# Four-layer routed attention and feed-forward network over four batches

A Trainium2 kernel in raw Bass, and a series of changes to it. Each change is traced through the code, then its result is given.

Five engine blocks run a hand-synchronised four-layer network, each looping over `NB` = 4 batches. SP loads the constants and weights once, then per batch loads `x`, the context tensors and twelve streamed weight chunks, and stores `x` to `out`. PE writes matmuls into eight PSUM banks, and ACT, DVE and Pool do activations, reductions and elementwise work in SBUF, where layers reuse areas such as `even`. `PLAN` gives each PSUM tile a bank and an index on it: `full` adds to `psum_filled`, `taken` adds to `psum_taken`, and `room`, `got` and `in_sbuf` wait for counts taken from that index. At the end of a batch SP clears the semaphores from `first` to `last` and releases the engines through `go`.

## The inputs

The reference program's inputs, by name, type and shape:

~~~text
x: float32 [4, 512, 256]
ctx_1024: float32 [4, 512, 256]
L0_xattn_wq: float32 [256, 256]
L0_xattn_bq: float32 [256]
L0_xattn_wk: float32 [256, 256]
L0_xattn_bk: float32 [256]
L0_xattn_wv: float32 [256, 256]
L0_xattn_bv: float32 [256]
L0_xattn_wo: float32 [256, 256]
L0_xattn_bo: float32 [256]
L0_ffn_routing_token: float32 [256]
L0_ffn_light_gamma: float32 [256]
L0_ffn_light_w1: float32 [256, 128]
L0_ffn_light_b1: float32 [128]
L0_ffn_light_w2: float32 [128, 256]
L0_ffn_light_b2: float32 [256]
L0_ffn_heavy_gamma: float32 [256]
L0_ffn_heavy_w1: float32 [256, 1024]
L0_ffn_heavy_b1: float32 [1024]
L0_ffn_heavy_w2: float32 [1024, 256]
L0_ffn_heavy_b2: float32 [256]
L1_xattn_W_reduce: float32 [256, 256]
L1_xattn_b_reduce: float32 [256]
L1_ffn_Wr: float32 [256, 8]
L1_ffn_router_bias: float32 [8]
L1_ffn_Wg: float32 [4, 256, 128]
L1_ffn_Wu: float32 [4, 256, 128]
L1_ffn_Wd: float32 [4, 128, 256]
L1_ffn_conv_w: float32 [4, 1, 256]
L1_ffn_conv_b: float32 [256]
L2_xattn_Wq: float32 [256, 256]
L2_xattn_Wk: float32 [256, 256]
L2_xattn_Wv: float32 [256, 256]
L2_xattn_Wp: float32 [256, 256]
L2_xattn_focusing_factor: float32 []
L2_ffn_router_w: float32 [256, 8]
L2_ffn_gate_w: float32 [8, 256, 256]
L2_ffn_up_w: float32 [8, 256, 256]
L2_ffn_down_w: float32 [8, 256, 256]
L2_ffn_shared_gate_w: float32 [256, 512]
L2_ffn_shared_up_w: float32 [256, 512]
L2_ffn_shared_down_w: float32 [512, 256]
L3_xattn_Wk1: float32 [256, 256]
L3_xattn_Wq1: float32 [256, 256]
L3_xattn_Wv1: float32 [256, 256]
L3_xattn_Wk2: float32 [256, 256]
L3_xattn_Wq2: float32 [256, 256]
L3_xattn_Wv2: float32 [256, 256]
L3_xattn_W1: float32 [256, 256]
L3_xattn_b1: float32 [256]
L3_xattn_W2: float32 [256, 256]
L3_xattn_b2: float32 [256]
L3_xattn_gamma: float32 [256]
L3_xattn_beta: float32 [256]
L3_ffn_w_gate: int32 [768, 256]
L3_ffn_w_up: int32 [768, 256]
L3_ffn_w_down: int32 [256, 768]
~~~

## The kernel

This version passes the check below. Parts that the changes do not touch are left out, as marked.

~~~python
from contextlib import ExitStack
import concourse.bass as bass
from concourse import mybir
F32 = mybir.dt.float32
BF16 = mybir.dt.bfloat16
I32 = mybir.dt.int32
ALU = mybir.AluOpType
ACT = mybir.ActivationFunctionType
AX_X = mybir.AxisListType.X
P = 128
NB, S, D = 4, 512, 256
NT = S // P
NH, DK = 16, 16
HG = 4
NG = NH // HG
BIG = 3.0e38
K_EFF = 256 * 9.0 / 8.0
TOP_HEAVY = 256
ROUNDS, ITERS = 4, 12
KEYW = 192
KEYPAD = 640
WIN = (512, 256, 288, 288)
WOFF = (0, 512, 768, 1056)
NSLOT = 2
CHUNK = 2048
WEIGHTS = [("wq", 1024), ("wk", 1024), ("wv", 512), ("wo", 512),
# ... lines 27 to 31 left out
WGROUPS = [("wq", "wo"), ("lw1", "lw2"), ("wred", "l1d"), ("w2q", "l2r"), ("k1", "f2")]
COLS = [("bq", 4), ("bk", 4), ("lgam", 2), ("hgam", 2), ("lb1", 1), ("hb1", 8), ("bred", 2),
        ("convw", 8), ("b1", 2), ("focus", 1)]
ROWS = [("bv", 256), ("bo", 256), ("lb2", 256), ("hb2", 256), ("convb", 256), ("b2", 256),
        ("gamma", 256), ("beta", 256), ("rt", 256), ("rbias", 8)]
CONST = [("rope", 512), ("fold", 128), ("ident", 128), ("gmask", 256), ("bmask", 136)]
CONSTB = [("identb", 128), ("mask0", 1344), ("band", 4 * KEYW), ("causal", 128), ("lt", 896), ("ge", 896)]
def offsets(table):
    at, out = 0, {}
    for name, n in table:
        out[name] = (at, n)
        at += n
    return out, at
def tiles_of_unit(u):
    qt = u // NG
    if qt == 0:
        return [(j,) for j in range(HG)]
    return ([None] if qt >= 2 else []) + [(0, 1), (2, 3)]
PT_TILES = [(u, heads) for u in range(NT * NG) for heads in tiles_of_unit(u)]
def psum_plan():
    out = []
    def use(key, bank):
        out.append((key, bank))
    def pair(name, banks):
        for i, bank in enumerate(banks):
            use((name, i), bank)
# ... lines 58 to 162 left out
def plan_o(use, n):
    u = PT_TILES[n][0]
    if u % NG == 0 and (n == 0 or PT_TILES[n - 1][0] != u):
        use(("O", u // NG), 7)
PLAN = psum_plan()
LN_INDEX = {0: 0, 1: 1, 2: 2, 3: 3, 4: 4, 5: 5, 6: 6, "6a": 7, "6b": 8, "6c": 9, 7: 10}
def network(nc, x_in, ctxT_in, ctxs_in, ctx0_in, w_in, stream_in, wint_in, cols_in, rows_in, const_in, constb_in, out):
    stack = ExitStack()
    with stack:
        def sb(name, shape, dt=F32):
            return stack.enter_context(nc.sbuf_tensor(name, shape, dt))
        def sem(name):
            return stack.enter_context(nc.semaphore(name))
# ... lines 176 to 188 left out
        def W(name, k=2):
            at, n = woff[name]
            return weights[:, at:at + n].rearrange("p (k n) -> p k n", k=k)
        def col(name, i=0):
            return cols[:, coff[name][0] + i:coff[name][0] + i + 1]
        def row(name, n=1):
            at, w = roff[name]
            r = rows[:, at:at + w]
            return r if n == 1 else r.unsqueeze(1).broadcast_to([P, n, w])
        def K(name):
            at, n = koff[name]
            return const[:, at:at + n]
        def KB(name):
            at, n = boff[name]
            return constb[:, at:at + n]
# ... lines 204 to 210 left out
        EVEN, ODD = 12288, 7168
# ... lines 212 to 214 left out
        def sm(n, shape=None):
            a = small[:, at_small[0]:at_small[0] + n]
            at_small[0] += n
            assert at_small[0] <= 512
            return a if shape is None else a.rearrange("p (a b) -> p a b", a=shape)
        class Area:
            def __init__(self, t, size):
                self.t, self.size, self.at = t, size, 0
            def take(self, n):
                a = self.t[:, self.at:self.at + n]
                self.at += n
                assert self.at <= self.size, self.at
                return a
        def v3(ap, a):
            return ap.rearrange("p (a b) -> p a b", a=a)
# ... lines 230 to 277 left out
        OT = probs[:, 0, 0:2]
        ctx0 = Ot[:, 0:2, 0:P]
        ar = Area(even, EVEN)
        kr1 = v3(ar.take(2 * KEYPAD), 2)
        P1 = v3(ar.take(NT * KEYW), NT)
        PT1 = v3(ar.take(NT * 256), NT)
        ar = Area(even, EVEN)
        V2 = ar.take(NT * 2 * 132).rearrange("p (t c n) -> p t c n", t=NT, c=2)
        fa = v3(ar.take(NT * D), NT)
        fb = v3(ar.take(NT * D), NT)
        yin = ar.take(NT * NH * 19).rearrange("p (t h n) -> p t h n", t=NT, h=NH)
        yout = ar.take(NT * NH * 19).rearrange("p (t h n) -> p t h n", t=NT, h=NH)
        ym = ar.take(2 * NT * D).rearrange("p (w t n) -> p w t n", w=2, t=NT)
        top8 = ar.take(NT * NH * 8).rearrange("p (t h n) -> p t h n", t=NT, h=NH)
        kvm = v3(ar.take(2 * 136), 2)
        qsT = v3(ar.take(2 * S), 2)
        y4 = v3(ar.take(NT * D), NT)
        yT4 = v3(ar.take(2 * S), 2)
        zr = v3(ar.take(16), 2)
        ar = Area(even, EVEN)
        K6 = [v3(ar.take(2 * S), 2) for _ in range(2)]
        V6 = [v3(ar.take(NT * D), NT) for _ in range(2)]
# ... lines 300 to 330 left out
        ps = stack.enter_context(nc.psum_tensor("ps", [P, 8, 512], F32))
        w_loaded = [sem(f"w_loaded{i}") for i in range(len(WGROUPS))]
        wint_loaded = sem("wint_loaded")
        const_loaded = sem("const_loaded")
        setup_done = sem("setup_done")
        setup_step = sem("setup_step")
        go = sem("go")
        passed = sem("passed")
        first = sem("batch_done")
        batch_done = first
        psum_filled = [sem(f"psum_filled{i}") for i in range(8)]
        psum_taken = [sem(f"psum_taken{i}") for i in range(8)]
        x_loaded = sem("x_loaded")
        ctx_loaded = sem("ctx_loaded")
        chunk_loaded = [sem(f"chunk_loaded{i}") for i in range(NSLOT)]
        out_stored = sem("out_stored")
        ln_stats = sem("ln_stats")
        ln_rstd = sem("ln_rstd")
        xn_ready = sem("xn_ready")
        x_biased = sem("x_biased")
        max_ready = sem("max_ready")
        global_ready = sem("global_ready")
        scol_ready = sem("scol_ready")
        rms_sum = sem("rms_sum")
        rms_ready = sem("rms_ready")
        xr_ready = sem("xr_ready")
        lse_max = sem("lse_max")
        ln_ready = sem("ln_ready")
        ce_ready = sem("ce_ready")
        ev_ready = sem("ev_ready")
        rowsum_ready = sem("rowsum_ready")
        total_ready = sem("total_ready")
        kcol_ready = sem("kcol_ready")
        score_ready = sem("score_ready")
        keypad_ready = sem("keypad_ready")
        max1_ready = sem("max1_ready")
        router_exp = sem("router_exp")
        cw_ready = sem("cw_ready")
        extra_ready = sem("extra_ready")
        conv_ready = sem("conv_ready")
        silu_ready = sem("silu_ready")
        ones_ready = sem("ones_ready")
        abs_ready = sem("abs_ready")
        log_ready = sem("log_ready")
        focus_in = sem("focus_in")
        focus_exp = sem("focus_exp")
        sparse_ready = sem("sparse_ready")
        affine_ready = sem("affine_ready")
        max6_ready = sem("max6_ready")
        h6_ready = sem("h6_ready")
        dve_step = sem("dve_step")
        act_step = sem("act_step")
        pool_step = sem("pool_step")
        last = pool_step
        def bank(key):
            return PLAN[key][0]
        def psb(key):
            return ps[:, PLAN[key][0], :]
        def got(eng, key):
            eng.wait_ge(psum_filled[PLAN[key][0]], PLAN[key][1] + 1)
            return psb(key)
        def in_sbuf(eng, key):
            eng.wait_ge(psum_taken[PLAN[key][0]], PLAN[key][1] + 1)
        def meet(eng, b):
            eng.drain().then_inc(batch_done, 1)
            eng.wait_ge(go, b + 1)
            eng.sem_inc(passed, 1)
        block = stack.enter_context(nc.Block())
        @block.sync
        def _(sp):
            sp.dma_start(cols[:, :], cols_in).then_inc(const_loaded, 16)
            sp.dma_start(rows[:, :], rows_in).then_inc(const_loaded, 16)
            sp.dma_start(const[:, :], const_in).then_inc(const_loaded, 16)
            sp.dma_start(constb[:, :], constb_in).then_inc(const_loaded, 16)
            for i, (a, z) in enumerate(WGROUPS):
                lo, hi = woff[a][0], woff[z][0] + woff[z][1]
                sp.dma_start(weights[:, lo:hi], w_in[:, lo:hi]).then_inc(w_loaded[i], 16)
            sp.dma_start(wint[:, :], wint_in).then_inc(wint_loaded, 16)
            with sp.Fori(0, NB) as b:
                sp.dma_start(x[:, :, :].rearrange("p t d -> p (t d)"),
                             x_in[bass.ds(b * P, P), :]).then_inc(x_loaded, 16)
                sp.dma_start(ctxT[:, :, :].rearrange("p t d -> p (t d)"),
                             ctxT_in[bass.ds(b * P, P), :]).then_inc(ctx_loaded, 16)
                sp.dma_start(ctxs[:, :, :].rearrange("p t d -> p (t d)"),
                             ctxs_in[bass.ds(b * P, P), :]).then_inc(ctx_loaded, 16)
                for k in range(2):
                    sp.dma_start(ctx0[:, k, :], ctx0_in[bass.ds(b * P, P), k * P:(k + 1) * P]).then_inc(ctx_loaded, 16)
                for c in range(12):
                    if c >= NSLOT:
                        got(sp, ("yh", 1) if c < 4 else ("Y5", c - 4, 1))
                    n = CHUNK if c < 2 else 1536
                    sp.dma_start(stream[:, c % NSLOT, 0:n],
                                 stream_in[c * P:(c + 1) * P, 0:n]).then_inc(chunk_loaded[c % NSLOT], 16)
                for i in range(2):
                    in_sbuf(sp, ("Y7", i))
                    sp.dma_start(out[bass.ds(b * P, P), i * 512:(i + 1) * 512],
                                 x[:, 2 * i:2 * i + 2, :].rearrange("p t d -> p (t d)")).then_inc(out_stored, 16)
                sp.wait_ge(out_stored, 32)
                sp.wait_ge(batch_done, 4)
                sp.sem_clear(range(first.num, last.num + 1))
                sp.drain().then_inc(go, 1)
        @block.gpsimd
        def _(pool):
            g = nc.gpsimd
            g.memset(eps6, 1e-6).then_inc(setup_step, 1)
            g.memset(mhalf, -0.5).then_inc(setup_step, 1)
            g.memset(onesk[:, :], 1.0 / K_EFF).then_inc(setup_step, 1)
            g.memset(cw.rearrange("p t e -> p (t e)"), 1.0).then_inc(setup_step, 1)
            g.memset(tb.rearrange("p t e -> p (t e)"), BIG).then_inc(setup_step, 1)
            pool.wait_ge(setup_step, 5)
            pool.drain().then_inc(setup_done, 1)
            pool.wait_ge(wint_loaded, 16)
            g.tensor_scalar(wl3, wint[:, :], 1.0 / 127.0, None, ALU.mult).then_inc(setup_done, 1)
            pool.wait_ge(const_loaded, 64)
            pool.wait_ge(setup_done, 2)
            with pool.Fori(0, NB) as b:
                n = [0]
                def link(ins):
                    n[0] += 1
                    ins.then_inc(pool_step, 1)
                    pool.wait_ge(pool_step, n[0])
                def rstd_of(idx, eps):
                    pool.wait_ge(ln_stats, idx + 1)
                    link(g.tensor_scalar(var, mv[:, :, 1], eps, None, ALU.add))
                    g.tensor_tensor(rstd, var, mhalf, ALU.pow).then_inc(ln_rstd, 1)
                def add_row(idx, name):
                    pool.wait_ge(xn_ready, NT * (idx + 1))
                    g.tensor_tensor(x[:, :, :], x[:, :, :], row(name, NT), ALU.add).then_inc(x_biased, 1)
                rstd_of(0, 1e-5)
# ... lines 460 to 466 left out
                add_row(1, "lb2")
                pool.wait_ge(rms_sum, 1)
                link(g.tensor_scalar(ss, ss, 1e-24, None, ALU.max))
                link(g.tensor_tensor(rmsr, ss, mhalf, ALU.pow))
# ... lines 471 to 475 left out
                add_row(3, "convb")
                pool.wait_ge(x_biased, 3)
                pool.wait_ge(cw_ready, 1)
                link(g.tensor_tensor(c46, cw[:, :, 4], cw[:, :, 6], ALU.add))
                for t in range(NT):
# ... lines 481 to 483 left out
                    g.tensor_tensor(extra[:, t, :], pa3, x[:, t, :], ALU.add).then_inc(extra_ready, 1)
                    pool.wait_ge(extra_ready, t + 1)
                g.memset(V2[:, :, :, 128:129], 1.0).then_inc(ones_ready, 1)
                g.memset(yin[:, :, :, 16:19], 1.0).then_inc(ones_ready, 1)
                rstd_of(4, 1e-5)
                rstd_of(5, 1e-5)
                rstd_of(6, 1e-5)
                rstd_of(7, 1e-3)
                pool.wait_ge(xn_ready, NT * 8)
                link(g.tensor_tensor(n1, n1, row("gamma", NT), ALU.mult))
                g.tensor_tensor(n1, n1, row("beta", NT), ALU.add).then_inc(affine_ready, 1)
                rstd_of(8, 1e-3)
                pool.wait_ge(xn_ready, NT * 9)
                link(g.tensor_tensor(n2, n2, row("gamma", NT), ALU.mult))
                g.tensor_tensor(n2, n2, row("beta", NT), ALU.add).then_inc(affine_ready, 1)
# ... lines 499 to 501 left out
                rstd_of(9, 1e-3)
                pool.wait_ge(xn_ready, NT * 10)
                link(g.tensor_tensor(n1, n1, row("gamma", NT), ALU.mult))
                g.tensor_tensor(n1, n1, row("beta", NT), ALU.add).then_inc(affine_ready, 1)
# ... lines 506 to 508 left out
        def _(pe):
            T = nc.tensor
            ident = K("ident")
            identb = KB("identb")
            pe.wait_ge(setup_done, 1)
            pe.wait_ge(const_loaded, 64)
            def room(key):
                if PLAN[key][1]:
                    pe.wait_ge(psum_taken[PLAN[key][0]], PLAN[key][1])
                return psb(key)
            def full(ins, key):
                ins.then_inc(psum_filled[bank(key)], 1)
            def mm(out_, lhs, rhs, ks, start=True, stop=True):
                ks = list(ks)
                for k in ks:
                    ins = T.matmul(out_, lhs(k), rhs(k), start=start and k == ks[0], stop=stop and k == ks[-1])
                return ins
            def tok(t):
                return slice(t * P, (t + 1) * P)
# ... lines 528 to 535 left out
            def transposed(name, src):
                for h in range(2):
                    o = room((name, h))
                    for t in range(NT):
                        ins = T.transpose(o[:, tok(t)], src(t, h), ident)
                    full(ins, (name, h))
            def token_major(key_of, act_T, w, n=D):
                for i in range(2):
                    o = room(key_of(i))
                    for t in (2 * i, 2 * i + 1):
                        ins = mm(o[:, (t % 2) * D:(t % 2) * D + n], lambda k: act_T[:, k, tok(t)],
                                 lambda k: w[:, k, 0:n], range(2))
                    full(ins, key_of(i))
            def chan_major(key, w, c, act_T):
                full(mm(room(key), lambda k: w[:, k, c:c + P], lambda k: act_T[:, k, :], range(2)), key)
            with pe.Fori(0, NB) as b:
# ... lines 552 to 647 left out
                def heavy_w(m):
                    c = stream[:, m // 4, :]
                    return c[:, 0:1024].rearrange("p (k n) -> p k n", k=2), c[:, 1024:2048].rearrange("p (m n) -> p m n", m=4)
                def branches():
# ... lines 652 to 671 left out
                    for i in range(2):
                        o = room(("yh", i))
                        for t in (2 * i, 2 * i + 1):
                            for m in range(8):
                                ins = T.matmul(o[:, (t % 2) * D:(t % 2 + 1) * D], hH[:, m, tok(t)],
                                               heavy_w(m)[1][:, m % 4, :], start=(m == 0), stop=(m == 7))
                                if t % 2 and m == 7:
                                    full(ins, ("yh", i))
                                yield
                work = branches()
                room("chain")
                done = 0
                share = (8, 8, 20, 16)
                for r in range(ROUNDS):
                    for i in range(ITERS):
                        n = r * ITERS + i
                        pe.wait_ge(rowsum_ready, n + 1)
                        ins = T.matmul(psb("chain")[:, n:n + 1], onesk[:, :], rs[:, n % 2:n % 2 + 1],
                                       start=True, stop=True)
                        if n == ROUNDS * ITERS - 1:
                            full(ins, "chain")
                        else:
                            ins.then_inc(total_ready, 1)
                        for _ in range((i + 1) * share[r] // ITERS - i * share[r] // ITERS):
                            next(work)
                for _ in work:
                    raise AssertionError
                pe.wait_ge(w_loaded[2], 16)
                xT_key = 2
                for h in range(2):
                    chan_major(("KT1", h), W("wred"), h * P, ctxT)
                xT(2)
# ... lines 704 to 706 left out
                for t in range(NT):
                    o = room(("S1", t))[:, 0:KEYW]
                    mm(o, lambda k: xnT[:, k, tok(t)], lambda k: kr1[:, k, t * P:t * P + KEYW], range(2), stop=False)
                    full(T.matmul(o, identb, KB("band")[:, t * KEYW:(t + 1) * KEYW], start=False, stop=True), ("S1", t))
                for t in range(NT):
                    in_sbuf(pe, ("S1", t))
# ... lines 713 to 723 left out
                def router(s, w):
                    key = f"RT{s}"
                    o = room(key)
                    for t in range(NT):
                        ins = mm(o[:, t * 8:t * 8 + 8], lambda k: xnT[:, k, tok(t)], lambda k: w[:, k, :], range(2))
                    full(ins, key)
# ... lines 730 to 762 left out
                token_major(lambda i: ("q4", i), xnT, W("w2q"))
                pe.wait_ge(sparse_ready, 1)
                pe.wait_ge(ones_ready, 2)
                in_sbuf(pe, ("v4", 0))
                in_sbuf(pe, ("v4", 1))
                for c in range(2):
# ... lines 769 to 772 left out
                    full(ins, ("KV4", c))
                pe.wait_ge(sparse_ready, 2)
                transposed("QT4", lambda t, h: ym[:, 1, t, h * P:(h + 1) * P])
                for key in (("KV4", 0), ("KV4", 1), ("QT4", 0), ("QT4", 1)):
# ... lines 777 to 792 left out
                def expert_w(e, part):
                    return stream[:, e % 2, part * 512:(part + 1) * 512].rearrange("p (k n) -> p k n", k=2)
# ... lines 795 to 867 left out
                token_major(lambda i: ("f6", i), h6, W("f2"))
                pe.wait_ge(setup_done, 2)
                xT(7)
                in_sbuf(pe, ("xT7", 0))
# ... lines 872 to 885 left out
        def _(act):
            A = nc.scalar.activation
            act.wait_ge(setup_done, 1)
            act.wait_ge(const_loaded, 64)
            def taken(ins, key):
                ins.then_inc(psum_taken[bank(key)], 1)
            def copy(key, dst, src=None):
                o = got(act, key)
                taken(A(dst, o if src is None else src(o), ACT.Copy), key)
            with act.Fori(0, NB) as b:
                n_step = [0]
                def link(ins):
                    n_step[0] += 1
                    ins.then_inc(act_step, 1)
                    act.wait_ge(act_step, n_step[0])
# ... lines 901 to 918 left out
                o = got(act, ("xT1", 0))
                A(xlT[:, 0, :], o, ACT.Copy, scale=col("lgam", 0))
                taken(A(xhT[:, 0, :], o, ACT.Copy, scale=col("hgam", 0)), ("xT1", 0))
                def gelu(key, dst, bias):
                    o = got(act, key)
                    taken(A(dst, o, ACT.Gelu, bias=bias), key)
                gelu(("h", "light"), hL, col("lb1"))
                act.wait_ge(lse_max, 1)
                link(A(hH[:, 7, :], krow, ACT.Exp, bias=nmax, accum_out=lsum))
                A(lnv, lsum, ACT.Ln, scale=1.0 / K_EFF).then_inc(ln_ready, 1)
                for r in range(ROUNDS):
                    act.wait_ge(ce_ready, r + 1)
                    A(ev, ce, ACT.Exp).then_inc(ev_ready, 1)
                    if r < 2:
                        for m in range(4 * r, 4 * r + 4):
                            gelu(("h", m), hH[:, m, :], col("hb1", m))
                    n = ITERS * (r + 1) - 1
                    if r == ROUNDS - 1:
                        got(act, "chain")
                        taken(A(lnv, psb("chain")[:, n:n + 1], ACT.Ln, scale=22026.465794806718), "chain")
                    else:
                        act.wait_ge(total_ready, n + 1)
                        A(lnv, psb("chain")[:, n:n + 1], ACT.Ln, scale=22026.465794806718).then_inc(ln_ready, 1)
                act.wait_ge(kcol_ready, 1)
                A(score, kcol, ACT.Exp).then_inc(score_ready, 1)
                for h in range(2):
                    o = got(act, ("KT1", h))
                    taken(A(kr1[:, h, 32:32 + S], o, ACT.Identity, bias=col("bred", h)), ("KT1", h))
                copy(("xT2", 0), xnT[:, 0, :])
                for t in range(NT):
                    act.wait_ge(max1_ready, t + 1)
                    taken(A(P1[:, t, :], psb(("S1", t))[:, 0:KEYW], ACT.Exp, bias=nm4[:, t:t + 1],
                            accum_out=den4[:, t:t + 1]), ("S1", t))
                copy(("xT3", 0), xnT[:, 0, :])
                o = got(act, "RT3")
                taken(A(sc.rearrange("p t e -> p (t e)"), o[:, 0:32], ACT.Sigmoid), "RT3")
                for e in range(4):
                    o = got(act, ("G3", e))
                    if e >= 2:
                        in_sbuf(act, ("U3", e - 2))
                    taken(A(sg3[:, e % 2, :], o, ACT.Silu), ("G3", e))
                def focus_abs(w):
                    for i in range(2):
                        o = got(act, (w, i))
                        A(fa[:, 2 * i:2 * i + 2, :].rearrange("p t d -> p (t d)"), o, ACT.Abs, scale=0.01).then_inc(abs_ready, 1)
                def focus_rest(w, i):
                    in_sbuf(act, (w, 0))
                    in_sbuf(act, (w, 1))
                    A(fa, fb, ACT.Ln, bias=eps6).then_inc(log_ready, 1)
                    act.wait_ge(focus_in, i + 1)
                    for t in range(NT):
                        A(fb[:, t, :], fa[:, t, :], ACT.Exp, bias=fmax[:, t:t + 1],
                          accum_out=psumm[:, t:t + 1]).then_inc(focus_exp, 1)
                focus_abs("k4")
                for i in range(2):
                    copy(("v4", i), V2[:, 2 * i:2 * i + 2, :, 0:P],
                         lambda o: o.rearrange("p (t c n) -> p t c n", t=2, c=2))
                copy(("xT4", 0), xnT[:, 0, :])
                focus_rest("k4", 0)
                act.wait_ge(sparse_ready, 1)
                focus_abs("q4")
                focus_rest("q4", 1)
                copy(("QT4", 0), qsT[:, 0, :])
                copy(("QT4", 1), qsT[:, 1, :])
                copy(("yT4", 0), yT4[:, 0, :])
                copy(("yT4", 1), yT4[:, 1, :])
                copy(("xT5", 0), xnT[:, 0, :])
                in_sbuf(act, "RT5")
                A(sc.rearrange("p t e -> p (t e)"), sc.rearrange("p t e -> p (t e)"), ACT.Exp).then_inc(router_exp, 1)
                for e in range(10):
                    for f in range(2):
# ... lines 990 to 999 left out
                def q_scaled(a, h):
                    o = got(act, ("Q6", a, h))
                    taken(A(Q6[:, h, :], o, ACT.Copy, scale=scale), ("Q6", a, h))
# ... lines 1003 to 1031 left out
        def _(dve):
            V = nc.vector
            dve.wait_ge(setup_done, 1)
            dve.wait_ge(const_loaded, 64)
            def taken(ins, key):
                ins.then_inc(psum_taken[bank(key)], 1)
            with dve.Fori(0, NB) as b:
                n_step = [0]
                def link(ins):
                    n_step[0] += 1
                    ins.then_inc(dve_step, 1)
                    dve.wait_ge(dve_step, n_step[0])
                def flat(ap):
                    return ap.rearrange("p t d -> p (t d)")
                def two(o):
                    return o.rearrange("p (t d) -> p t d", t=2)
                def copy(key, dst):
                    taken(V.tensor_copy(dst, got(dve, key)), key)
                def norm(s, src, dst):
                    idx = LN_INDEX[s]
                    for t in range(NT):
                        link(V.bn_stats(stats[:, t, :], src[:, t, :]))
                    for t in range(NT):
                        ins = V.bn_aggr(mv[:, t, :], stats[:, t, :])
                    ins.then_inc(ln_stats, 1)
                    dve.wait_ge(ln_rstd, idx + 1)
                    for t in range(NT):
                        V.tensor_scalar(dst[:, t, :], src[:, t, :], mv[:, t, 0:1], rstd[:, t:t + 1],
                                        ALU.subtract, ALU.mult).then_inc(xn_ready, 1)
# ... lines 1061 to 1075 left out
                def row_max(u):
                    for j in range(HG):
                        got(dve, ("S", u, j))
                    V.reduce_max(nm[:, u % 2, :], ps[:, 0:HG, 0:WIN[u // NG]], AX_X, negate=True).then_inc(max_ready, 1)
                row_max(0)
                for n, (u, heads) in enumerate(PT_TILES):
# ... lines 1082 to 1093 left out
                def add_to_x(name):
                    for i in range(2):
                        o = got(dve, (name, i))
                        xs = flat(x[:, 2 * i:2 * i + 2, :])
                        taken(V.tensor_tensor(xs, xs, o, ALU.add), (name, i))
                    in_sbuf(dve, (name, 0))
                    in_sbuf(dve, (name, 1))
# ... lines 1101 to 1119 left out
                link(V.tensor_scalar(krow, srow, LOG_N_K, None, ALU.min))
                V.reduce_max(nmax, krow, AX_X, negate=True).then_inc(lse_max, 1)
                dve.wait_ge(lse_max, 1)
                dve.wait_ge(ln_ready, 1)
                link(V.scalar_tensor_tensor(lsh[:, 0:1], lnv, -SHIFT, nmax, ALU.add, ALU.subtract))
                for r in range(ROUNDS):
                    V.tensor_scalar(ce, scol, lsh[:, r % 2:r % 2 + 1], 60.0, ALU.subtract, ALU.min).then_inc(ce_ready, 1)
                    dve.wait_ge(ev_ready, r + 1)
                    for i in range(ITERS):
                        n = r * ITERS + i
                        if i == 0:
                            level = EXP_SHIFT
                        else:
                            dve.wait_ge(total_ready, n)
                            level = psb("chain")[:, n - 1:n]
                        V.tensor_scalar(jc, ev, level, 0.0, ALU.min, ALU.add,
                                        accum_out=rs[:, n % 2:n % 2 + 1]).then_inc(rowsum_ready, 1)
                        dve.wait_ge(rowsum_ready, n + 1)
                    if r == ROUNDS - 1:
                        in_sbuf(dve, "chain")
                    else:
                        dve.wait_ge(ln_ready, r + 2)
                    link(V.scalar_tensor_tensor(lsh[:, (r + 1) % 2:(r + 1) % 2 + 1], lnv, -(SHIFT + 10.0),
                                                lsh[:, r % 2:r % 2 + 1], ALU.add, ALU.add))
                link(V.tensor_scalar(lfin, lsh[:, 0:1], SHIFT, None, ALU.add))
                link(V.tensor_scalar(krow, srow, lfin, 0.0, ALU.subtract, ALU.min))
                link(V.tensor_scalar(krow, krow, -103.97, None, ALU.max))
                link(V.tensor_scalar(kcol, scol, lfin, 0.0, ALU.subtract, ALU.min))
                V.tensor_scalar(kcol, kcol, -103.97, None, ALU.max).then_inc(kcol_ready, 1)
                dve.wait_ge(kcol_ready, 1)
                for t in range(NT):
# ... lines 1151 to 1175 left out
                for t in range(NT):
                    o = got(dve, ("S1", t))
                    V.reduce_max(nm4[:, t:t + 1], o[:, 0:KEYW], AX_X, negate=True).then_inc(max1_ready, 1)
                for t in range(NT):
                    o = got(dve, ("PT1", t))
# ... lines 1181 to 1224 left out
                def gated(gkey, ukey, sg, dst):
                    in_sbuf(dve, gkey)
                    o = got(dve, ukey)
                    taken(V.tensor_tensor(dst, sg, o, ALU.mult), ukey)
                dve.wait_ge(extra_ready, NT)
                for e in range(4):
                    gated(("G3", e), ("U3", e), sg3[:, e % 2, :], hid3[:, e % 2, :])
                    if e == 0:
                        for i in range(2):
# ... lines 1234 to 1236 left out
                            in_sbuf(dve, ("CT3", i))
                    else:
                        weighted(lambda i: ("Y3", e - 1, i), lambda t: cw[:, t, e - 1:e])
                weighted(lambda i: ("Y3", 3, i), lambda t: cw[:, t, 3:4])
                in_sbuf(dve, ("Y3", 3, 0))
                def focus(w, i):
                    for j in range(2):
                        o = two(got(dve, (w, j)))
                        dve.wait_ge(abs_ready, 2 * i + j + 1)
                        for t in (2 * j, 2 * j + 1):
                            ins = V.scalar_tensor_tensor(fb[:, t, :], o[:, t % 2, :], 1.0, fa[:, t, :], ALU.mult, ALU.max,
                                                         accum_out=fsum[:, t:t + 1])
                        taken(ins, (w, j))
                        in_sbuf(dve, (w, j))
                    dve.wait_ge(log_ready, i + 1)
                    link(V.tensor_scalar(fa, fa, col("focus"), None, ALU.mult))
                    V.reduce_max(fmax, fa, AX_X, negate=True).then_inc(focus_in, 1)
                    link(V.tensor_scalar(fsum, fsum, -1.0 / D, -1e-6, ALU.mult, ALU.add))
                    dve.wait_ge(focus_exp, NT * (i + 1))
                    link(V.reciprocal(fco, psumm))
                    link(V.tensor_tensor(fco, fco, fsum, ALU.mult))
                    for t in range(NT):
                        ins = V.tensor_scalar(yin[:, t, :, 0:DK], fb[:, t, :].rearrange("p (h n) -> p h n", h=NH),
                                              fco[:, t:t + 1], None, ALU.mult)
                    link(ins)
                    for t in range(NT):
                        for h in range(NH):
                            ins = V.max(top8[:, t, h, :], yin[:, t, h, 0:DK])
                    link(ins)
                    link(V.memset(top8[:, :, :, 5:8], 1.0))
                    for t in range(NT):
                        for h in range(NH):
                            ins = V.match_replace(yout[:, t, h, :], top8[:, t, h, :], yin[:, t, h, :], 0.0)
                    link(ins)
                    V.tensor_copy(ym[:, i].rearrange("p t (h n) -> p t h n", h=NH),
                                  yout[:, :, :, 0:DK]).then_inc(sparse_ready, 1)
                    dve.wait_ge(sparse_ready, i + 1)
                norm(4, x, xn)
                copy(("xT4", 1), xnT[:, 1, :])
                dve.wait_ge(ones_ready, 2)
                focus("k4", 0)
                focus("q4", 1)
                for c in range(2):
                    o = got(dve, ("KV4", c))
                    bm = K("bmask")
# ... lines 1282 to 1314 left out
                for a in range(2):
                    for t in range(NT):
                        n = (t + 1) * P if a == 0 else S
                        o = got(dve, ("S6", a, t))
                        V.reduce_max(nm4[:, t:t + 1], o[:, 0:n], AX_X, negate=True).then_inc(max6_ready, 1)
                    res = xn if a == 0 else n1
                    if a == 1:
# ... lines 1322 to 1361 left out
LOG_N_K = 0.5753641449035618
SHIFT = 20.0
EXP_SHIFT = 485165195.4097903
def out_tile(dve, V, got, taken, link, n, rden, den, Ot):
    u, heads = PT_TILES[n]
    if u % NG == NG - 1 and heads is not None and heads[-1] == HG - 1:
        qt = u // NG
        o = got(dve, ("O", qt))
        link(V.reciprocal(rden, den[:, qt, :]))
        taken(V.tensor_tensor(Ot[:, qt, :].rearrange("p (h n) -> p h n", h=NH),
                              o[:, 0:D].rearrange("p (h n) -> p h n", h=NH),
                              rden.unsqueeze(2).broadcast_to([P, NH, DK]), ALU.mult), ("O", qt))
def _constants(np):
    import ml_dtypes
    c = {}
    inv = (1.0 / 10000.0 ** (np.arange(0, DK, 2, dtype=np.float32) / np.float32(DK))).astype(np.float32)
    f = np.arange(S, dtype=np.float32)[:, None] * inv[None, :]
    emb = np.concatenate([f, f], 1)
    cos, sin = np.cos(emb).astype(np.float32), np.sin(emb).astype(np.float32)
    rope = np.zeros((P, S), np.float32)
    for j in range(HG):
        rope[32 * j:32 * j + 16] = cos.T
        rope[32 * j + 16:32 * j + 24] = -sin.T[0:8]
        rope[32 * j + 24:32 * j + 32] = sin.T[8:16]
    c["rope"] = rope * np.float32(0.5)
    r = np.arange(P)
    c["fold"] = ((r[:, None] // 32 == r[None] // 32) & (r[:, None] % 16 == r[None] % 16)).astype(np.float32)
    c["ident"] = np.eye(P, dtype=np.float32)
    c["gmask"] = (r[:, None] // 32 == (np.arange(D)[None] // DK) % HG).astype(np.float32)
    bm = np.zeros((P, 136), np.float32)
    bm[:, :P] = r[:, None] // DK == r[None] // DK
    bm[:, P:] = r[:, None] // DK == np.arange(8)[None]
    c["bmask"] = bm
    i = np.arange(S)[:, None]
    j = np.arange(S)[None]
    blocked = (np.abs(i - j) > 128) | (j > i)
    blocked &= ~((i < 16) | (j < 16))
    m = np.where(blocked, -1e30, 0.0)
    parts = [m[0:128], m[128:256, 0:256]]
    for qt in (2, 3):
        rows = m[qt * P:(qt + 1) * P]
        g = np.full((P, 32), -1e30)
        g[:, 0:16] = rows[:, 0:16]
        parts += [rows[:, (qt - 1) * P:(qt + 1) * P], g]
    c["mask0"] = np.concatenate(parts, 1)
    band = []
    for t in range(NT):
        q = t * P + r[:, None]
        k = t * P - 32 + np.arange(KEYW)[None]
        band.append(np.where((np.abs(q - k) <= 20) & (k >= 0) & (k < S), 0.0, -1e8))
    c["band"] = np.concatenate(band, 1)
    c["causal"] = np.where(r[None] > r[:, None], -1e30, 0.0)
    c["identb"] = np.eye(P)
    lt = (np.arange(896)[None] - 384 < r[:, None])
    c["lt"], c["ge"] = lt * 1.0, 1.0 - lt
    a = np.concatenate([c[n] for n, _ in CONST], 1).astype(np.float32)
    z = np.concatenate([c[n] for n, _ in CONSTB], 1).astype(ml_dtypes.bfloat16)
    return a, z
def _layout(np, i):
    def rows_of(w):
        return w.reshape(-1, P, w.shape[1]).transpose(1, 0, 2).reshape(P, -1)
    def padded_heads(w):
        h = w.reshape((NH, DK) + w.shape[1:])
        partner = np.concatenate([h[:, 1::2], h[:, ::2]], 1)
        return np.concatenate([h, partner], 1).reshape((NH * 32,) + w.shape[1:])
    def reversed_heads(w):
        return w.reshape(NH, DK, D)[:, ::-1].reshape(D, D)
    w = {"wq": rows_of(padded_heads(i["L0_xattn_wq"]).T), "wk": rows_of(padded_heads(i["L0_xattn_wk"]).T),
         "wv": rows_of(i["L0_xattn_wv"].T), "wo": rows_of(i["L0_xattn_wo"].T),
         "lw1": rows_of(i["L0_ffn_light_w1"]), "lw2": rows_of(i["L0_ffn_light_w2"]),
         "wred": rows_of(i["L1_xattn_W_reduce"].T), "l1r": rows_of(i["L1_ffn_Wr"]),
         "l1g": np.concatenate([rows_of(e) for e in i["L1_ffn_Wg"]], 1),
         "l1u": np.concatenate([rows_of(e) for e in i["L1_ffn_Wu"]], 1),
         "l1d": np.concatenate([rows_of(e) for e in i["L1_ffn_Wd"]], 1),
         "w2q": rows_of(reversed_heads(i["L2_xattn_Wq"]).T), "w2k": rows_of(reversed_heads(i["L2_xattn_Wk"]).T),
         "w2v": rows_of(i["L2_xattn_Wv"].T), "w2p": rows_of(i["L2_xattn_Wp"].T), "l2r": rows_of(i["L2_ffn_router_w"]),
         "k1": rows_of(i["L3_xattn_Wk1"]), "q1": rows_of(i["L3_xattn_Wq1"]), "v1": rows_of(i["L3_xattn_Wv1"]),
         "k2": rows_of(i["L3_xattn_Wk2"]), "q2": rows_of(i["L3_xattn_Wq2"]), "v2": rows_of(i["L3_xattn_Wv2"]),
         "f1": rows_of(i["L3_xattn_W1"]), "f2": rows_of(i["L3_xattn_W2"])}
    heavy1, heavy2 = i["L0_ffn_heavy_w1"], i["L0_ffn_heavy_w2"]
    chunks = [np.concatenate([rows_of(heavy1[:, c * 512:(c + 1) * 512]), rows_of(heavy2[c * 512:(c + 1) * 512])], 1)
              for c in range(2)]
    def expert(g, u, d):
        z = np.zeros((P, CHUNK - 1536), g.dtype)
        return np.concatenate([rows_of(g), rows_of(u), rows_of(d), z], 1)
    chunks += [expert(i["L2_ffn_gate_w"][e], i["L2_ffn_up_w"][e], i["L2_ffn_down_w"][e]) for e in range(8)]
    chunks += [expert(i["L2_ffn_shared_gate_w"][:, f], i["L2_ffn_shared_up_w"][:, f], i["L2_ffn_shared_down_w"][f])
               for f in (slice(0, 256), slice(256, 512))]
    c = {"bq": padded_heads(i["L0_xattn_bq"]).reshape(4, P).T, "bk": padded_heads(i["L0_xattn_bk"]).reshape(4, P).T,
         "lgam": i["L0_ffn_light_gamma"].reshape(2, P).T, "hgam": i["L0_ffn_heavy_gamma"].reshape(2, P).T,
         "lb1": i["L0_ffn_light_b1"].reshape(1, P).T, "hb1": i["L0_ffn_heavy_b1"].reshape(8, P).T,
         "bred": i["L1_xattn_b_reduce"].reshape(2, P).T,
         "convw": i["L1_ffn_conv_w"].reshape(4, 2, P).transpose(2, 1, 0).reshape(P, 8),
         "b1": i["L3_xattn_b1"].reshape(2, P).T,
         "focus": np.broadcast_to(np.reshape(i["L2_xattn_focusing_factor"], (1, 1)), (P, 1))}
    r = {"bv": i["L0_xattn_bv"], "bo": i["L0_xattn_bo"], "lb2": i["L0_ffn_light_b2"], "hb2": i["L0_ffn_heavy_b2"],
         "convb": i["L1_ffn_conv_b"], "b2": i["L3_xattn_b2"], "gamma": i["L3_xattn_gamma"],
         "beta": i["L3_xattn_beta"], "rt": i["L0_ffn_routing_token"], "rbias": i["L1_ffn_router_bias"]}
    const, constb = _constants(np)
    ctx = i["ctx_1024"]
    shifted = np.zeros((NB, 5 * P, D), ctx.dtype)
    shifted[:, 32:32 + S] = ctx
    return {
        "x": i["x"].reshape(NB, NT, P, D).transpose(0, 2, 1, 3).reshape(NB * P, NT * D),
        "ctxT": ctx.reshape(NB, S, 2, P).transpose(0, 3, 2, 1).reshape(NB * P, 2 * S),
        "ctxs": shifted.reshape(NB, 5, P, D).transpose(0, 2, 1, 3).reshape(NB * P, 5 * D),
        "ctx0": np.tile(ctx[:, 0:32].reshape(NB, 1, 32, 2, P), (1, HG, 1, 1, 1)).transpose(0, 4, 3, 1, 2).reshape(NB * P, 2 * P),
        "weights": np.concatenate([w[n] for n, _ in WEIGHTS], 1),
        "stream": np.concatenate(chunks, 0),
        "wint": np.concatenate([rows_of(i["L3_ffn_w_gate"].T), rows_of(i["L3_ffn_w_up"].T),
                                rows_of(i["L3_ffn_w_down"].T)], 1),
        "cols": np.concatenate([c[n] for n, _ in COLS], 1),
        "rows": np.broadcast_to(np.concatenate([r[n] for n, _ in ROWS])[None], (P, sum(n for _, n in ROWS))),
        "const": const, "constb": constb}
def kernel(**inputs):
# ... lines 1477 to 1482 left out
    for name, a in _layout(_np, {k: _np.asarray(v) for k, v in inputs.items()}).items():
        a = _np.ascontiguousarray(a)
        arrays[f"in_{name}"] = a
        args.append(nc.dram_tensor(f"in_{name}", a.shape, _mybir.dt.from_np(a.dtype), kind="ExternalInput").ap())
    args.append(nc.dram_tensor("out_x", (NB * P, NT * D), _mybir.dt.float32, kind="ExternalOutput").ap())
# ... lines 1488 to 1491 left out
~~~

## The check

Each version is built for the chip and then run in the instruction-level simulator with its race detector on. The run must end, and the outputs must be finite and agree with the reference within bounds. A version can fail by a data race (a PSUM bank conflict among them), a semaphore race, a deadlock, NaN or inf, wrong values, a read of memory that it has not written, or a refusal by the build. The simulator fills memory that was never written with NaN and refuses most reads of bytes that still belong to an earlier tile.

## Change 1, to the kernel above

~~~diff
--- before.py
+++ after.py
@@ -438,10 +438,10 @@
             g.memset(cw.rearrange("p t e -> p (t e)"), 1.0).then_inc(setup_step, 1)
             g.memset(tb.rearrange("p t e -> p (t e)"), BIG).then_inc(setup_step, 1)
             pool.wait_ge(setup_step, 5)
-            pool.drain().then_inc(setup_done, 1)
+            pool.wait_ge(const_loaded, 64)
+            g.tensor_copy(constb[:, :], even[:, 0:bn]).then_inc(setup_done, 1)
             pool.wait_ge(wint_loaded, 16)
             g.tensor_scalar(wl3, wint[:, :], 1.0 / 127.0, None, ALU.mult).then_inc(setup_done, 1)
-            pool.wait_ge(const_loaded, 64)
             pool.wait_ge(setup_done, 2)
             with pool.Fori(0, NB) as b:
                 n = [0]
~~~

The change replaces Pool's setup `drain` with a wait on `const_loaded` and a `tensor_copy` from `even[:, 0:bn]` into `constb`, which now increments `setup_done`; the later `const_loaded` wait is removed. Two things are to be checked: whether the setup memsets are complete when `setup_done` reaches 1, and whether `even[:, 0:bn]` holds the constants when the `tensor_copy` reads it.

The memsets of `eps6`, `mhalf`, `onesk`, `cw` and `tb` each add 1 to `setup_step`, and Pool passes `pool.wait_ge(setup_step, 5)` only when all five have. The `tensor_copy` stands behind that wait and makes the first increment of `setup_done`. A count of 1 therefore still covers the memsets, and that place holds.

SP's four `const_loaded` loads fill `cols`, `rows`, `const` and `constb`. The awaited 64 = 4 × 16 says that the constants lie in `constb` and says nothing about `even`. SP's other setup loads go to `weights` and `wint`, and its batch loads go to `x`, `ctxT`, `ctxs`, `ctx0` and `stream`. PE, ACT and DVE each open with a wait for `setup_done` to reach 1, which is the copy's own increment, so none of them can have stored into `even` earlier.

No setup line names `even` as a destination, so the copy reads columns that were never written. A chip would be harmed too: the copy replaces the constants already loaded in `constb` with leftovers, and every `KB` view then reads those.

Verdict: it reads memory that it has not written, or goes out of bounds.

Result: the version read memory that it had not written, or went out of bounds.

~~~text
RuntimeError: Attempt to read data for sbuf tensor even (id: 20) accessed memory that's uninitialized
~~~

## Change 2, to the kernel above

~~~diff
--- before.py
+++ after.py
@@ -401,7 +401,7 @@
             sp.dma_start(cols[:, :], cols_in).then_inc(const_loaded, 16)
             sp.dma_start(rows[:, :], rows_in).then_inc(const_loaded, 16)
             sp.dma_start(const[:, :], const_in).then_inc(const_loaded, 16)
-            sp.dma_start(constb[:, :], constb_in).then_inc(const_loaded, 16)
+            sp.dma_start(even[:, 0:bn], constb_in).then_inc(const_loaded, 16)
             for i, (a, z) in enumerate(WGROUPS):
                 lo, hi = woff[a][0], woff[z][0] + woff[z][1]
                 sp.dma_start(weights[:, lo:hi], w_in[:, lo:hi]).then_inc(w_loaded[i], 16)
@@ -438,10 +438,10 @@
             g.memset(cw.rearrange("p t e -> p (t e)"), 1.0).then_inc(setup_step, 1)
             g.memset(tb.rearrange("p t e -> p (t e)"), BIG).then_inc(setup_step, 1)
             pool.wait_ge(setup_step, 5)
-            pool.drain().then_inc(setup_done, 1)
+            pool.wait_ge(const_loaded, 64)
+            g.tensor_copy(constb[:, :], even[:, 0:bn]).then_inc(setup_done, 1)
             pool.wait_ge(wint_loaded, 16)
             g.tensor_scalar(wl3, wint[:, :], 1.0 / 127.0, None, ALU.mult).then_inc(setup_done, 1)
-            pool.wait_ge(const_loaded, 64)
             pool.wait_ge(setup_done, 2)
             with pool.Fori(0, NB) as b:
                 n = [0]
@@ -1372,7 +1372,6 @@
                               o[:, 0:D].rearrange("p (h n) -> p h n", h=NH),
                               rden.unsqueeze(2).broadcast_to([P, NH, DK]), ALU.mult), ("O", qt))
 def _constants(np):
-    import ml_dtypes
     c = {}
     inv = (1.0 / 10000.0 ** (np.arange(0, DK, 2, dtype=np.float32) / np.float32(DK))).astype(np.float32)
     f = np.arange(S, dtype=np.float32)[:, None] * inv[None, :]
@@ -1415,7 +1414,7 @@
     lt = (np.arange(896)[None] - 384 < r[:, None])
     c["lt"], c["ge"] = lt * 1.0, 1.0 - lt
     a = np.concatenate([c[n] for n, _ in CONST], 1).astype(np.float32)
-    z = np.concatenate([c[n] for n, _ in CONSTB], 1).astype(ml_dtypes.bfloat16)
+    z = np.concatenate([c[n] for n, _ in CONSTB], 1).astype(np.float32)
     return a, z
 def _layout(np, i):
     def rows_of(w):
~~~

The change keeps the `CONSTB` constants in float32 in DRAM, loads them into `even[:, 0:bn]`, and has Pool copy them into `constb`, with that copy incrementing `setup_done`. Two things are to be checked: whether nothing overwrites `even[:, 0:bn]` before the `tensor_copy` has read it, and whether every reader of `constb` waits for that copy through `setup_done`.

The fourth `const_loaded` load now fills `even[:, 0:bn]`, and Pool's copy waits for 64 = 4 × 16, so all four loads have landed. SP's remaining loads go to `weights`, `wint`, `x`, `ctxT`, `ctxs`, `ctx0` and `stream`, none of which touches `even[:, 0:bn]`. Later `even` is scratch: ACT fills `kr1` and `P1`, DVE fills `ym`, Pool memsets `V2` and `yin`. ACT and DVE first wait for `setup_done` at 1, and Pool's loop follows `pool.wait_ge(setup_done, 2)`. Pool makes only two increments. The Trainium skill's GPSIMD Engine Reference says a core starts an instruction once its share of the previous one is finished, so the `wl3` scaling cannot complete ahead of the copy. Both counts therefore include the copy, and those writes follow its read.

PE reads `identb` and `KB("band")` behind the same wait at the head of its block. ACT and DVE carry it too, and Pool's loop has the stronger one. The `CONSTB` widths sum to 4160 columns, inside `EVEN` = 12288. The array now leaves the host as float32, and the copy narrows it into `constb`. Each reader finds finished constants.

Verdict: it passes the check.

Result: the version passed the check.

## Change 3, to the kernel above

This one passes the check and is taken as given; later changes start from it.

~~~diff
--- before.py
+++ after.py
@@ -371,6 +371,7 @@
         silu_ready = sem("silu_ready")
         ones_ready = sem("ones_ready")
         abs_ready = sem("abs_ready")
+        leaky_ready = sem("leaky_ready")
         log_ready = sem("log_ready")
         focus_in = sem("focus_in")
         focus_exp = sem("focus_exp")
~~~

## Change 4, on top of change 3

~~~diff
--- before.py
+++ after.py
@@ -286,8 +286,7 @@
         fa = v3(ar.take(NT * D), NT)
         fb = v3(ar.take(NT * D), NT)
         yin = ar.take(NT * NH * 19).rearrange("p (t h n) -> p t h n", t=NT, h=NH)
-        yout = ar.take(NT * NH * 19).rearrange("p (t h n) -> p t h n", t=NT, h=NH)
-        ym = ar.take(2 * NT * D).rearrange("p (w t n) -> p w t n", w=2, t=NT)
+        ym = ar.take(2 * NT * 260).rearrange("p (w t n) -> p w t n", w=2, t=NT)
         top8 = ar.take(NT * NH * 8).rearrange("p (t h n) -> p t h n", t=NT, h=NH)
         kvm = v3(ar.take(2 * 136), 2)
         qsT = v3(ar.take(2 * S), 2)
@@ -687,12 +686,8 @@
                     for i in range(ITERS):
                         n = r * ITERS + i
                         pe.wait_ge(rowsum_ready, n + 1)
-                        ins = T.matmul(psb("chain")[:, n:n + 1], onesk[:, :], rs[:, n % 2:n % 2 + 1],
-                                       start=True, stop=True)
-                        if n == ROUNDS * ITERS - 1:
-                            full(ins, "chain")
-                        else:
-                            ins.then_inc(total_ready, 1)
+                        T.matmul(psb("chain")[:, n:n + 1], onesk[:, :], rs[:, n % 2:n % 2 + 1],
+                                 start=True, stop=True).then_inc(total_ready, 1)
                         for _ in range((i + 1) * share[r] // ITERS - i * share[r] // ITERS):
                             next(work)
                 for _ in work:
@@ -933,13 +928,10 @@
                     if r < 2:
                         for m in range(4 * r, 4 * r + 4):
                             gelu(("h", m), hH[:, m, :], col("hb1", m))
+                    act.wait_ge(total_ready, ITERS * (r + 1))
                     n = ITERS * (r + 1) - 1
-                    if r == ROUNDS - 1:
-                        got(act, "chain")
-                        taken(A(lnv, psb("chain")[:, n:n + 1], ACT.Ln, scale=22026.465794806718), "chain")
-                    else:
-                        act.wait_ge(total_ready, n + 1)
-                        A(lnv, psb("chain")[:, n:n + 1], ACT.Ln, scale=22026.465794806718).then_inc(ln_ready, 1)
+                    ins = A(lnv, psb("chain")[:, n:n + 1], ACT.Ln, scale=22026.465794806718)
+                    ins.then_inc(ln_ready, 1)
                 act.wait_ge(kcol_ready, 1)
                 A(score, kcol, ACT.Exp).then_inc(score_ready, 1)
                 for h in range(2):
@@ -962,9 +954,8 @@
                     for i in range(2):
                         o = got(act, (w, i))
                         A(fa[:, 2 * i:2 * i + 2, :].rearrange("p t d -> p (t d)"), o, ACT.Abs, scale=0.01).then_inc(abs_ready, 1)
-                def focus_rest(w, i):
-                    in_sbuf(act, (w, 0))
-                    in_sbuf(act, (w, 1))
+                def focus_rest(i):
+                    act.wait_ge(leaky_ready, NT * (i + 1))
                     A(fa, fb, ACT.Ln, bias=eps6).then_inc(log_ready, 1)
                     act.wait_ge(focus_in, i + 1)
                     for t in range(NT):
@@ -975,10 +966,10 @@
                     copy(("v4", i), V2[:, 2 * i:2 * i + 2, :, 0:P],
                          lambda o: o.rearrange("p (t c n) -> p t c n", t=2, c=2))
                 copy(("xT4", 0), xnT[:, 0, :])
-                focus_rest("k4", 0)
+                focus_rest(0)
                 act.wait_ge(sparse_ready, 1)
                 focus_abs("q4")
-                focus_rest("q4", 1)
+                focus_rest(1)
                 copy(("QT4", 0), qsT[:, 0, :])
                 copy(("QT4", 1), qsT[:, 1, :])
                 copy(("yT4", 0), yT4[:, 0, :])
@@ -1136,10 +1127,7 @@
                         V.tensor_scalar(jc, ev, level, 0.0, ALU.min, ALU.add,
                                         accum_out=rs[:, n % 2:n % 2 + 1]).then_inc(rowsum_ready, 1)
                         dve.wait_ge(rowsum_ready, n + 1)
-                    if r == ROUNDS - 1:
-                        in_sbuf(dve, "chain")
-                    else:
-                        dve.wait_ge(ln_ready, r + 2)
+                    dve.wait_ge(ln_ready, r + 2)
                     link(V.scalar_tensor_tensor(lsh[:, (r + 1) % 2:(r + 1) % 2 + 1], lnv, -(SHIFT + 10.0),
                                                 lsh[:, r % 2:r % 2 + 1], ALU.add, ALU.add))
                 link(V.tensor_scalar(lfin, lsh[:, 0:1], SHIFT, None, ALU.add))
@@ -1247,8 +1235,8 @@
                         for t in (2 * j, 2 * j + 1):
                             ins = V.scalar_tensor_tensor(fb[:, t, :], o[:, t % 2, :], 1.0, fa[:, t, :], ALU.mult, ALU.max,
                                                          accum_out=fsum[:, t:t + 1])
-                        taken(ins, (w, j))
-                        in_sbuf(dve, (w, j))
+                            ins.then_inc(leaky_ready, 1)
+                    dve.wait_ge(leaky_ready, NT * (i + 1))
                     dve.wait_ge(log_ready, i + 1)
                     link(V.tensor_scalar(fa, fa, col("focus"), None, ALU.mult))
                     V.reduce_max(fmax, fa, AX_X, negate=True).then_inc(focus_in, 1)
@@ -1267,10 +1255,8 @@
                     link(V.memset(top8[:, :, :, 5:8], 1.0))
                     for t in range(NT):
                         for h in range(NH):
-                            ins = V.match_replace(yout[:, t, h, :], top8[:, t, h, :], yin[:, t, h, :], 0.0)
-                    link(ins)
-                    V.tensor_copy(ym[:, i].rearrange("p t (h n) -> p t h n", h=NH),
-                                  yout[:, :, :, 0:DK]).then_inc(sparse_ready, 1)
+                            ins = V.match_replace(ym[:, i, t, h * DK:h * DK + 19], top8[:, t, h, :], yin[:, t, h, :], 0.0)
+                    ins.then_inc(sparse_ready, 1)
                     dve.wait_ge(sparse_ready, i + 1)
                 norm(4, x, xn)
                 copy(("xT4", 1), xnT[:, 1, :])
~~~

The change drops `yout` so that `match_replace` writes 19-wide slices of a widened `ym`, and orders "chain" and `focus` through `total_ready`, `ln_ready` and `leaky_ready`. Two things are to be checked: whether each head's 16 columns of `ym` end with that head's values, and whether `psum_filled` and `psum_taken` reach every count `PLAN` makes an engine wait for.

`match_replace` for head h writes `ym` columns 16h to 16h + 18. Three of these belong to head h + 1, whose instruction comes next on DVE's queue and writes them again. Head 15 ends at column 258 of 260. These lines stand in `focus`, which DVE reaches only after the chain rounds.

Let `PLAN["chain"]` be bank b, index k. The k earlier tiles on b are filled and taken, so `room("chain")` passes. The 48 chain matmuls now increment only `total_ready`, and ACT's last `Ln` only `ln_ready`. Both `psum_filled[b]` and `psum_taken[b]` stay at k, while `PLAN` still counts the tile.

The next tile on b has index k + 1. PE's `room` waits for `psum_taken[b]` to reach k + 1. That needs the consumer's `taken`, behind a `got` that waits for `psum_filled[b]` at k + 2, and that fill stands behind PE's `room`. PE and consumer hold each other, and Pool starves on `ln_stats`.

`focus` also drops `taken(ins, (w, j))`, a second fault of this kind, met later because `focus` follows the chain.

Verdict: it deadlocks.

Result: the version deadlocked.

~~~text
DeadlockException: Deadlock detected!
simulate(): machine quiescent with 48 timeline(s) still parked — deadlock:
  core 0 I-1339: parked on DeviceAcquire { device: Engine { engine: PE, component: WAIT_STAGE }, role: OTHER, parts: DeviceParts { mask: 65535, mode: 0 } }
  core 0 I-1339: parked on SemWait { wait: SyncWait { sync_type: semaphore, id: 122, ant_name: Some("psum_taken2"), wait_mode: sem_ge_imm, wait_value: Some(21), wait_reg: None }, receive_overhead_ns: 29 }
  core 0 I-1340: parked on DeviceAcquire { device: Engine { engine: PE, component: WAIT_STAGE }, role: OTHER, parts: DeviceParts { mask: 65535, mode: 0 } }
  core 0 I-1342: parked on DeviceAcquire { device: Engine { engine: PE, component: WAIT_STAGE }, role: OTHER, parts: DeviceParts { mask: 65535, mode: 0 } }
[cut]
~~~
